# A change to a kernel

A Trainium2 kernel in raw Bass. Each change is traced through the code before it is run; then its result is given, and at the end why.

## The inputs

The reference program's inputs, by name, type and shape:

~~~text
x: float32 [12500, 256]
src: int32 [200000]
dst: int32 [200000]
edge_weight: float32 [200000]
L0_gnn_W1: float32 [256, 256]
L0_gnn_b1: float32 [256]
L0_gnn_W2: float32 [256, 256]
L0_gnn_b2: float32 [256]
L0_ffn_router_w: float32 [8, 256]
L0_ffn_w1: float32 [8, 256, 256]
L0_ffn_b1: float32 [8, 256]
L0_ffn_w2: float32 [8, 256, 256]
L0_ffn_b2: float32 [8, 256]
~~~

## The kernel

This version passes the check below. Parts that the changes do not touch are left out, as marked.

~~~python
from contextlib import ExitStack
import concourse.bass as bass
from concourse import mybir
F32 = mybir.dt.float32
I32 = mybir.dt.int32
U32 = mybir.dt.uint32
ALU = mybir.AluOpType
ACT = mybir.ActivationFunctionType
AX = mybir.AxisListType
P = 128
N, D, NEDGE, NEXP = 12500, 256, 200000, 8
KD = D // P
NB = -(-N // P)
NP = NB * P
LAST = N - (NB - 1) * P
GE = 512
GT = GE // P
R = 4
MR = 5
NI = 98
NG = NI * R
NT = NG * GT
LO, HI = 16, 6
W = LO * HI
GQ = 98
GC = NG // GQ
FULLC = NEDGE // (GQ * GE)
REST = NEDGE - FULLC * GQ * GE
RESTQ, RESTE = REST // GE, REST % GE
PAD = P
DUMMY = PAD + NP
ACCW = DUMMY + P
DTOP, DNONE = NB + 1, NB
EPS = 1e-5
TINY = 1.2e-38
CH = 24
DT = 2
XS = 7
YS = 14
SG = 8
QG = 4
ST = SG * GT
NS = NG // SG
SB = 10
LOW = (W - LO) // LO
OC = NP // LO + LOW
OH = -(-OC // 2)
DENSE = (39,16,12,10)
PH = len(DENSE)
GD = sum(DENSE)
ND = GD * GT
FIRST = [sum(DENSE[:p]) for p in range(PH + 1)]
WTS = (3,4,4,5)
WT = max(WTS)
DW = 128
PIECES = 2
HB = NB // PIECES
KW = WT * HB
HOT = 4
LOWS = 8
TB = 4
FINAL = 2
SHORT = R * (NI - 1) + FINAL - (NG - GD)
PER = [R - 1] * SHORT + [R] * (NI - 1 - SHORT) + [FINAL]
CUM = [sum(PER[:i]) for i in range(NI + 1)]
NG1 = CUM[NI]
NS1 = 98
NSL = max(NS1, NI)
TILES = 4
BLOCKS = 4
GAP = 3
EARLY, AT_SLOT = 3, 89
assert NG1 == NG - GD and 0 < SHORT < NI - 2 and KW <= 512 and NS1 >= NI and GD <= GQ and PIECES * HB == NB and TILES <= HOT
assert NB % 2 == 0 and NG * GE >= NEDGE and FULLC == GC - 1 and R * GT == 16 and NI == NB == YS * (NI // YS) == 2 * NS and NG == NS * SG == GQ * QG and QG == GC
def dense_places():
    tiles, tile_at, block_at, sum_at, n = [], [], [], [], R
    for p, groups in enumerate(DENSE):
        for c in range(PIECES):
            tiles += [(p, c, t) for t in range(FIRST[p] * GT, FIRST[p + 1] * GT)]
            tile_at += [n + t // TILES for t in range(groups * GT)]
            n = tile_at[-1] + 1
            block_at += [n + b // BLOCKS for b in range(HB)]
            n = block_at[-1] + 1
            sum_at.append(n)
            n += GAP
    return tiles, tile_at, block_at, sum_at
TILE, TILE_AT, BLOCK_AT, SUM_AT = dense_places()
assert SUM_AT[-1] < CUM[AT_SLOT + 1]
def build(nc, x, src, dst, ew, gw1, gb1, gw2, gb2, rw, ew1, eb1, ew2, eb2, out):
    ctx = ExitStack()
    def sb(name, shape, dt=F32):
        return ctx.enter_context(nc.sbuf_tensor(name, shape, dt))
    def pb(name):
        return ctx.enter_context(nc.psum_tensor(name, [P, 512], F32))
    def sem(name):
        return ctx.enter_context(nc.semaphore(name))
    ytab = [nc.dram_tensor(f"ytab{l}", [NP + l * P, D], F32).ap() for l in range(2)]
    gtab = nc.dram_tensor("gtab", [4, NG], F32).ap()
    dtab = nc.dram_tensor("dtab", [2, P], F32).ap()
    ptab = nc.dram_tensor("ptab", [1, 1], F32).ap()
    accbuf = sb("accbuf", [P, KD * ACCW])
    accT = accbuf[:, :].rearrange("p (k n) -> p k n", k=KD)
    first_edge = accT[:, 0, 0:PAD]
    valid = accbuf[0:1, PAD + NP:PAD + NP + 2 * P][:, 0:2 * NSL].rearrange("o (l s) -> o l s", l=2)
    small = accbuf[0:1, KD * ACCW - P:KD * ACCW]
    resb = sb("resb", [P, 2 * D])
    b2_last = sb("b2_last", [P, D])
    past = resb[:, 0:ND]
    out_of = sb("out_of", [P, 2 * PH])
    worst = sb("worst", [1, 1])
    wbuf = sb("wbuf", [P, 2 * NEXP * KD * D])
    GW = GC * GE
    def edges_at(n):
        return wbuf[0:GQ, n * GW:(n + 1) * GW].rearrange("q (c e) -> q c e", c=GC)
    dst_f, src_f, ew_g, rel_g = (edges_at(n) for n in range(4))
    dst_i, src_i = dst_f.bitcast(I32), src_f.bitcast(I32)
    at = [0]
    def behind(words, parts=P):
        v = wbuf[0:parts, at[0]:at[0] + words]
        at[0] += words
        return v
    win = behind(QG * HI * GQ, QG * LO).rearrange("l (c s) -> l c s", s=GQ)
    ohbuf = behind(GC * OC)
    onehot = ohbuf.rearrange("q (c n) -> q c n", c=GC)
    cols = ohbuf[0:W, 0:OC]
    assert at[0] <= 3 * GW
    at[0] = 3 * GW
    winT = behind(GC * W, GQ)
    degT = behind(P, NB)
    mean2, dif, sq = behind(NB), behind(NB), behind(NB)
    lnscale, lnbias, lnsc_f, lnbi_f = behind(NB), behind(NB), dif, sq
    zeros = behind(3 * W)
    assert at[0] <= 4 * GW and GC * OC <= GC * 2 * OH
    mat = wbuf[:, 0:DW * HB]
    mat_nodes = mat.rearrange("p (h d) -> p h d", d=DW)
    at[0] = DW * HB
    key_s = [behind(KW) for u in range(HOT)]
    low_s = [behind(P) for u in range(LOWS - 3)]
    iota_k = behind(KW)
    assert at[0] <= 4 * GW
    w1_s = wbuf[:, 0:NEXP * KD * D].rearrange("p (e k n) -> p e k n", e=NEXP, k=KD)
    w2_s = wbuf[:, NEXP * KD * D:].rearrange("p (e k n) -> p e k n", e=NEXP, k=KD)
    work = sb("work", [P, 11 * D])
    at2 = [0]
    def tile(words):
        v = work[:, at2[0]:at2[0] + words]
        at2[0] += words
        return v
    x2, tok, free, lin = tile(D), tile(D), tile(D), tile(D)
    tokS = [tile(KD * P).rearrange("p (k n) -> p k n", k=KD) for u in range(2)]
    front = [tile(D) for u in range(2)]
    hS = tile(2 * KD * P).rearrange("p (u k n) -> p u k n", u=2, k=KD)
    aggS = tile(KD * P).rearrange("p (k n) -> p k n", k=KD)
    assert at2[0] == 11 * D
    hS2 = work[:, 8 * D:10 * D]
    rows_in = [x2, free, hS2[:, 0:D], hS2[:, D:2 * D]]
    low_t, key_t = work[:, 5 * D:5 * D + ND], [work[:, 8 * D - ND:8 * D], past]
    low_s += [work[:, 5 * D + ND:5 * D + ND + P], b2_last[:, 0:P], b2_last[:, P:2 * P]]
    assert 2 * ND + P <= 3 * D
    assert len(rows_in) == TB
    at2[0] = 0
    def row(words):
        return tile(words)[0:1, :]
    rows = row(4 * NG).rearrange("o (t g) -> o t g", t=4)
    one = row(1)
    xcum = row(NG + 1)
    taken = row(2 * (NSL + 1)).rearrange("o (l s) -> o l s", l=2)
    slotf = row(5 * NSL).rearrange("o (t s) -> o t s", t=5)
    plain = row(1)
    assert at2[0] <= 11 * D
    srcT = sb("srcT", [P, NT], I32)
    relT = sb("relT", [P, NT])
    ewT = sb("ewT", [P, NT])
    msg = sb("msg", [P, MR * GT, D])
    sel = sb("sel", [P, R * GT, W])
    msgw = msg[:, :, :].rearrange("p c n -> p (c n)")
    loT, hiT, dstT = msgw[:, 0:NT], msgw[:, NT:2 * NT], msgw[:, 2 * NT:3 * NT]
    NH = NB // 2
    stats = msgw[:, 3 * NT:3 * NT + NH * 6].rearrange("p (b t) -> p b t", t=6)
    minus_mean, square_sum = (msgw[:, 3 * NT + (6 + n) * NH:3 * NT + (7 + n) * NH] for n in range(2))
    lo_i, hi_i = loT.bitcast(I32), hiT.bitcast(I32)
    y1 = msg[:, 0:YS, :]
    selw = sel[:, :, :].rearrange("p c w -> p (c w)")
    onelo = selw[:, 0:2 * DT * P].rearrange("p (h k n) -> p h k n", h=2, k=DT)
    onehi = selw[:, 2 * DT * P:2 * DT * (P + NB)].rearrange("p (h k n) -> p h k n", h=2, k=DT)
    wlo = selw[:, 0:2 * ST * LO].rearrange("p (h k n) -> p h k n", h=2, k=ST)
    whi = selw[:, 2 * ST * LO:2 * ST * (LO + HI)].rearrange("p (h k n) -> p h k n", h=2, k=ST)
    xidx = sb("xidx", [P, GT], I32)
    xrel = sb("xrel", [P, GT])
    ident = sb("ident", [P, P])
    iota = sb("iota", [P, P])
    gmin = sb("gmin", [GQ, GC])
    gmax = sb("gmax", [GQ, GC])
    ints = sb("ints", [GQ, GC], I32)
    gbase = sb("gbase", [GQ, GC])
    gextra = sb("gextra", [GQ, GC])
    gcol = sb("gcol", [GQ, GC])
    tbase = sb("tbase", [1, NG], I32)
    textra = sb("textra", [1, NG + 1], I32)
    tgeneral = sb("tgeneral", [1, 1], I32)
    tslot = sb("tslot", [1, 5, NSL], I32)
    tmat = sb("tmat", [1, ND], I32)
    tcol = sb("tcol", [1, PH], I32)
    is_plain = sb("is_plain", [P, 1])
    dinv = sb("dinv", [P, NB + 2])
    gw = [sb(f"gw{l}", [P, KD, D]) for l in range(2)]
    gb = [sb(f"gb{l}", [P, D]) for l in range(2)]
    rwT = sb("rwT", [P, KD, NEXP])
    b1_s = sb("b1_s", [P, NEXP, KD])
    b2_s = [*(gw[l][:, k, :] for l in range(2) for k in range(KD)), gb[0], lin, free, b2_last]
    xS = [sb(f"xS{u}", [P, D]) for u in range(2)]
    yS = xS
    unread = [t.rearrange("p (k n) -> p k n", k=KD) for t in (xS[1][:, :], b2_s[-1][:, :])]
    h1, h1T = tok, tokS[0]
    res = [resb[:, u * D:(u + 1) * D] for u in range(2)]
    rw_s, b1_r = res[0][0:NEXP, :], res[1][0:NEXP * KD, 0:P]
    st1 = sb("st1", [P, 6])
    mv1 = sb("mv1", [P, 2])
    var1 = sb("var1", [P, 1])
    halfi = sb("halfi", [P, 1], I32)
    rs = sb("rs", [P, 1])
    nt1 = sb("nt1", [P, 1])
    nt2 = sb("nt2", [P, 1])
    lg = sb("lg", [P, NEXP])
    top = sb("top", [P, 8])
    topi = sb("topi", [P, 8], U32)
    topf = sb("topf", [P, 2])
    gap = sb("gap", [P, 1])
    th = sb("th", [P, 1])
    wts = sb("wts", [P, 2])
    pick = sb("pick", [P, NEXP])
    comb = [sb(f"comb{u}", [P, NEXP]) for u in range(2)]
    part = [pb(f"part{i}") for i in range(2)]
    psG, psT = pb("psG"), pb("psT")
    psH = [pb(f"psH{i}") for i in range(2)]
    psY = [pb(f"psY{i}") for i in range(2)]
    y1banks = [*part, psG, *psH, *psY]
    wbanks, cbanks = [*part, psG, *psY], part
    degs, degsT = psT[0:NB, LOW * LO:LOW * LO + P], psT[:, 3 * W:3 * W + NB]
    wide = [*part, *psH]
    ps_first, ps_out = part[0][:, 0:ND], part[0][0:1, 384:384 + P]
    assert ND <= 384
    def sums_of(l, n):
        return wide[n % len(wide)] if l == 0 else part[n % 2]
    ps_lin = psG[:, 0:D]
    ps_tab, ps_h1, ps_y2 = psG[:, D:2 * D], psT[:, 0:D], psT[:, D:2 * D]
    ps_tok, ps_lg = psT[:, 0:D], psT[:, D:D + NEXP]
    held = {e: sem(f"held_{n}") for e, n in ((nc.vector, "dve"), (nc.scalar, "act"), (nc.tensor, "pe"), (nc.sync, "sp"), (nc.gpsimd, "pool"))}
    def hold(eng):
        eng.sem_inc(held[eng], 1)
    s_pads = sem("s_pads")
    s_dst = sem("s_dst")
    s_ew = sem("s_ew")
    s_src = sem("s_src")
    s_rel = sem("s_rel")
    s_srcf = sem("s_srcf")
    s_const = sem("s_const")
    s_spare = sem("s_spare")
    s_wts = sem("s_wts")
    s_experts = sem("s_experts")
    s_chain = sem("s_chain")
    s_gout = sem("s_gout")
    s_grow = sem("s_grow")
    s_gready = sem("s_gready")
    s_edgeT = sem("s_edgeT")
    s_edgeC = sem("s_edgeC")
    s_tables = sem("s_tables")
    s_digits = sem("s_digits")
    s_onelo = sem("s_onelo")
    s_onehi = sem("s_onehi")
    s_hieq = sem("s_hieq")
    s_degT = sem("s_degT")
    s_degmm = sem("s_degmm")
    s_wlo = sem("s_wlo")
    s_wheq = sem("s_wheq")
    s_whi = sem("s_whi")
    s_wmm = sem("s_wmm")
    s_win = sem("s_win")
    s_iota = sem("s_iota")
    s_onehot = sem("s_onehot")
    s_winT = sem("s_winT")
    s_winC = sem("s_winC")
    s_cols = sem("s_cols")
    s_colsA = sem("s_colsA")
    s_colsD = sem("s_colsD")
    s_deg = sem("s_deg")
    s_stats = sem("s_stats")
    s_mean = sem("s_mean")
    s_square = sem("s_square")
    s_gcol = sem("s_gcol")
    s_rwt = sem("s_rwt")
    s_x = [sem(f"s_xin{j}") for j in range(NB // XS)]
    s_std = sem("s_std")
    s_var = sem("s_var")
    s_dinv = sem("s_dinv")
    s_dtab = sem("s_dtab")
    s_edges = sem("s_edges")
    s_ends = sem("s_ends")
    s_past = sem("s_past")
    s_iotak = sem("s_iotak")
    s_plain = sem("s_plain")
    s_hot = sem("s_hot")
    s_lowt = sem("s_lowt")
    s_apart = sem("s_apart")
    s_low = sem("s_low")
    s_outer = sem("s_outer")
    s_mat = sem("s_mat")
    s_rowsin = [sem(f"s_rowsin{r}") for r in range(TB)]
    s_block = sem("s_block")
    s_dense = sem("s_dense")
    s_y1 = sem("s_y1")
    s_y1T = sem("s_y1T")
    s_y1C = sem("s_y1C")
    s_y1out = [sem(f"s_y1out{i}") for i in range(YS)]
    s_msg = [sem(f"s_msg{r}") for r in range(MR)]
    s_sel = sem("s_sel")
    s_part = sem("s_part")
    s_added = sem("s_added")
    s_xfree = [sem(f"s_xfree{l}") for l in range(2)]
    s_xidx = [sem(f"s_xidx{l}") for l in range(2)]
    s_xmsg = [sem(f"s_xmsg{l}") for l in range(2)]
    s_xsel = [sem(f"s_xsel{l}") for l in range(2)]
    s_xpart = [sem(f"s_xpart{l}") for l in range(2)]
    s_xdone = [sem(f"s_xdone{l}") for l in range(2)]
    s_agg = [sem(f"s_agg{l}") for l in range(2)]
    s_lin = [sem(f"s_lin{l}") for l in range(2)]
    s_linD = [sem(f"s_linD{l}") for l in range(2)]
    s_h1 = sem("s_h1")
    s_h1T = sem("s_h1T")
    s_h1C = sem("s_h1C")
    s_tab = sem("s_tab")
    s_y2 = sem("s_y2")
    s_y2T = sem("s_y2T")
    s_y2C = sem("s_y2C")
    s_y2out = sem("s_y2out")
    s_xl = [sem(f"s_xl{u}") for u in range(2)]
    s_x2 = sem("s_x2")
    s_ln = sem("s_ln")
    s_tok = sem("s_tok")
    s_tokT = sem("s_tokT")
    s_tokC = sem("s_tokC")
    s_front = sem("s_front")
    s_lg = sem("s_lg")
    s_lgD = sem("s_lgD")
    s_gap = sem("s_gap")
    s_th = sem("s_th")
# ... lines 347 to 355 left out
    def words(eng, ap, n, low, high, why="they were worked out of node numbers below N, within these bounds"):
        _, v = nc.values_load_multi_w_load_instructions(ap, engines=[eng.engine], min_val=low, max_val=high,
                                                        skip_runtime_bounds_check_because=why)
        return v[0:n]
    def general(eng):
        return words(eng, tgeneral[0:1, 0:1], 1, 0, 1)[0]
    def bases_at(eng, group, n):
        return words(eng, tbase[0:1, group:group + n], n, PAD - (W - LO), DUMMY - LO)
    C1, E1, C2, E2, ROW = range(5)
    def slot_word(eng, t, k):
        low, high = {C1: (PAD, DUMMY), E1: (0, NB + 1), C2: (PAD, DUMMY), E2: (0, NB + 1), ROW: (0, N - P)}[t]
        return words(eng, tslot[0:1, t, k - 1:k], 1, low, high)[0]
    class Slot:
        def __init__(self, k, u, pair=None, col=None, entry=None, row=None):
            self.k, self.u, self.pair = k, u, (k + u) // 2 if pair is None else pair
            self.col, self.entry, self.row = col, entry, row
    def late(eng, l, body):
        def places(n):
            if isinstance(n, int) and n == 0 and l == 1:
                return dict(col=PAD + N - P, entry=DTOP, row=N - P)
            c = n * -P + (NB - 1) * P
            return dict(col=c + PAD, entry=n * -1 + (NB - 1), row=c)
        slots = (NS1, NI)[l]
        for n in range(2):
            body(Slot(slots + 1 + n, (slots + 1 + n) % 2, **places(n)))
        with eng.Fori(1, NB // 2) as j:
            for u in range(2):
                body(Slot(j * 2 + (slots + 1 + u), (slots + 1 + u) % 2, pair=j + (NI // 2 + 1), **places(j * 2 + u)))
    def wait(eng, s, count):
        if not isinstance(count, int):
            eng.wait_ge(s, count)
        elif count > 0:
            eng.wait_ge(s, count)
    def stand(eng, slot):
        if not isinstance(slot.k, int):
            hold(eng)
    NTR = 4 * GC
    def xblock(b, n=P):
        return accT[0:n, :, PAD + b * P:PAD + (b + 1) * P]
    turns = [(a, c) for c in range(GC) for a in range(2)] + [(a, c) for a in (2, 3) for c in range(GC)]
    @block.sync
# ... lines 397 to 410 left out
        def further(l):
            with sp.Fori(0, NG) as g:
                sp.wait_ge(s_xfree[l], g + 1)
                hold(sp)
                sp.dma_start(xidx[:, :], srcT[:, bass.ds(g * GT, GT)]).then_inc(s_xidx[l], 16)
        def store_y2(s):
            sp.wait_ge(s_y2, s.k)
            wait(sp, s_y2out, s.k * 16 - 16)
            stand(sp, s)
            sp.dma_start(ytab[1][bass.ds(s.col - PAD, P), :], yS[s.u][:, :]).then_inc(s_y2out, 16)
        def load_x2(s):
            wait(sp, s_x2, s.k - 2)
            stand(sp, s)
            sp.dma_start(xS[s.u][:, :], x[bass.ds(s.row, P), :]).then_inc(s_xl[s.u], 16)
        def store_out(s):
            sp.wait_ge(s_yadd, s.k * NEXP)
            wait(sp, s_out, s.k * 16 - 16)
            stand(sp, s)
            sp.dma_start(out[bass.ds(s.row, P), :], res[s.u][:, :]).then_inc(s_out, 16)
        def both(s):
            load_x2(s)
            store_out(s)
        def load_rows(j):
            wait(sp, s_block, j - TB + 1)
            b = j % NB
            sp.dma_start(rows_in[j % TB], ytab[0][b * P:(b + 1) * P, :]).then_inc(s_rowsin[j % TB], 16)
# ... lines 437 to 468 left out
    def _(pool):
        pool.memset(ident[:, :], 0.0).then_inc(s_const, 1)
        pool.iota(iota[:, :], [[1, P]], base=0, channel_multiplier=0, allow_small_or_imprecise_dtypes=True).then_inc(s_const, 1)
        pool.wait_ge(s_const, 2)
        pool.affine_select(out=ident[:, :], in_=ident[:, :], compare_op=ALU.not_equal, fill=1.0, base=0,
# ... lines 474 to 476 left out
        for t in range(NS):
# ... lines 478 to 482 left out
            if 2 * SB <= t < 2 * SB + GC:
                pool.wait_ge(s_edgeC, NTR)
                pool.iota(onehot[:, t - 2 * SB, :], [[1, OC]], base=0, channel_multiplier=0,
                          allow_small_or_imprecise_dtypes=True).then_inc(s_iota, 1)
        pool.iota(iota_k, [[1, KW]], base=0, channel_multiplier=0, allow_small_or_imprecise_dtypes=True).then_inc(s_iotak, 1)
        pool.wait_ge(s_tables, 1)
        with pool.If(general(pool) > 0):
# ... lines 490 to 521 left out
    def _(act):
# ... lines 523 to 540 left out
        def means(i):
            b = 2 * i + 1
            act.wait_ge(s_x[b // XS], XS * 16)
            wait(act, s_mean, i)
            act.activation(unread[0], xblock(b), ACT.Copy, scale=-1.0 / D,
                           accum_out=minus_mean[:, i:i + 1]).then_inc(s_mean, 1)
        def squares(i):
            act.wait_ge(s_mean, i + 1)
            wait(act, s_square, i)
            act.activation(unread[1], xblock(2 * i + 1), ACT.Square, bias=minus_mean[:, i:i + 1],
                           accum_out=square_sum[:, i:i + 1]).then_inc(s_square, 1)
# ... lines 552 to 590 left out
        def sums(l, s):
            wait(act, s_lin[l], s.k - 1)
            if l == 0:
                wait(act, s_y2C, s.k - 2)
            stand(act, s)
            act.activation(aggS[:, :, :], accT[:, :, bass.ds(s.col, P)], ACT.Copy).then_inc(s_agg[l], 1)
        def hidden1(s):
            act.wait_ge(s_h1T, s.k)
            wait(act, s_tab, s.k - 1)
            stand(act, s)
            act.activation(h1T[:, :, :], ps_h1.rearrange("p (k n) -> p k n", k=KD), ACT.Copy).then_inc(s_h1C, 1)
        def table2(s):
            act.wait_ge(s_tab, s.k)
            wait(act, s_y2out, (s.k - 2) * 16)
            wait(act, s_y2T, s.k - 2)
            stand(act, s)
            act.activation(yS[s.u][:, :], ps_tab, ACT.Copy).then_inc(s_y2, 1)
        def back(s, taken):
            act.wait_ge(s_y2T, s.k)
            act.wait_ge(s_agg[0], taken)
            stand(act, s)
            act.activation(accT[:, :, bass.ds(s.col, P)], ps_y2.rearrange("p (k n) -> p k n", k=KD), ACT.Copy).then_inc(s_y2C, 1)
        def token(s):
            act.wait_ge(s_tokT, s.k)
            wait(act, s_h, (s.k - 2) * NEXP)
            wait(act, s_lg, s.k - 2)
            stand(act, s)
            act.activation(tokS[s.u][:, :, :], ps_tok.rearrange("p (k n) -> p k n", k=KD), ACT.Copy).then_inc(s_tokC, 1)
        def tanh(s):
            act.wait_ge(s_gap, s.k)
            wait(act, s_comb, s.k - 1)
            stand(act, s)
            act.activation(th[:, :], gap[:, :], ACT.Tanh, scale=0.5).then_inc(s_th, 1)
        def gelu(s, e):
            act.wait_ge(s_h, (s.k - 1) * NEXP + e + 1)
            wait(act, s_y, (s.k - 1) * NEXP + e - 1)
            stand(act, s)
            for m in range(KD):
                g = act.activation(hS[:, e % 2, m, :], psH[e % 2][:, m * P:(m + 1) * P], ACT.Gelu, bias=b1_s[:, e, m:m + 1])
            g.then_inc(s_gelu, 1)
        def late0(s):
            sums(0, s)
            hidden1(s)
            table2(s)
            back(s, s.k)
        def late1(s):
            sums(1, s)
            token(s)
            tanh(s)
            for e in range(NEXP):
                gelu(s, e)
# ... lines 642 to 644 left out
        def lows(n):
            tiles = [b for b, at_n in enumerate(TILE_AT) if at_n == n]
            for b in tiles:
                wait(act, s_outer, b - LOWS + 1)
                act.activation(low_s[b % LOWS], iota[:, :], ACT.Abs, bias=low_t[:, TILE[b][2]:TILE[b][2] + 1]).then_inc(s_apart, 1)
            for b in tiles:
                act.wait_ge(s_apart, b + 1)
                act.activation(low_s[b % LOWS], low_s[b % LOWS], ACT.Relu, scale=-1.0, bias=iota[:, 1:2]).then_inc(s_low, 1)
        act.wait_ge(s_lowt, 1)
        for n in range(CUM[1] + 1):
# ... lines 655 to 703 left out
    def _(pe):
# ... lines 705 to 720 left out
        def window_columns(c):
            if c == 0:
                pe.wait_ge(s_edgeC, NTR)
                pe.wait_ge(s_win, len(wbanks))
            wait(pe, s_winC, c - 1)
            for k in range(HI):
                t = pe.transpose(psH[c % 2][0:GQ, k * QG * LO:(k + 1) * QG * LO], win[:, c * HI + k, :], ident[0:QG * LO, 0:QG * LO])
            t.then_inc(s_winT, 1)
        def node_columns(c):
            pe.wait_ge(s_winC, c + 1)
            pe.wait_ge(s_onehot, c + 1)
            if c == 0:
                pe.wait_ge(s_past, 3)
            for u in range(2):
                to = min(OC, (u + 1) * OH)
                m = pe.matmul(cbanks[u][0:W, 0:to - u * OH], winT[:, c * W:(c + 1) * W], onehot[0:GQ, c, u * OH:to],
                              start=(c == 0), stop=(c == GC - 1))
            return m
        turn(0)
        turn(1)
        for t in range(NS):
# ... lines 742 to 752 left out
            if t == 2 * SB + 8:
                pe.wait_ge(s_edges, 1)
                pe.wait_ge(s_edgeC, 1)
                pe.wait_ge(s_win, 1)
                pe.matmul(ps_first, first_edge, relT[:, 0:ND], start=True, stop=True).then_inc(s_ends, 1)
            if t == 2 * SB + 17:
                pe.wait_ge(s_past, 1)
# ... lines 760 to 774 left out
        pe.wait_ge(s_colsD, 1)
        pe.matmul(psT[0:NB, 0:3 * W], cols[:, 0:NB], zeros[0:W, :], start=True, stop=False, skip_group_check=True)
        last_m = P // LO - 1 + LOW
        for m in range(last_m + 1):
            t = pe.matmul(psT[0:NB, m * LO:m * LO + W], cols[:, m:m + (NB - 1) * (P // LO) + 1:P // LO], ident[0:W, 0:W],
                          start=False, stop=m == last_m, skip_group_check=True)
        t.then_inc(s_deg, 1)
        def deg_step(j, h, first, last):
            pe.wait_ge(s_onelo, j * 2 + h + 1)
            pe.wait_ge(s_onehi, j * 2 + h + 1)
            for k in range(DT):
                m = pe.matmul(degs, onehi[:, h, k, :], onelo[:, h, k, :], start=first and k == 0,
                              stop=last and k == DT - 1, skip_group_check=True)
            m.then_inc(s_degmm, 1)
        pe.wait_ge(s_tables, 1)
# ... lines 790 to 806 left out
        def sums(l, s):
            pe.wait_ge(s_agg[l], s.k)
            wait(pe, s_linD[l], s.k - 1)
            if l == 0:
                wait(pe, s_y2, s.k - 1)
            stand(pe, s)
            for k in range(KD):
                if l == 0:
                    m = pe.matmul(ps_lin, aggS[:, k, :], gw[0][:, k, :], start=(k == 0), stop=(k == KD - 1))
                else:
                    m = pe.transpose(ps_lin[:, k * P:(k + 1) * P], aggS[:, k, :], ident[:, :])
            m.then_inc(s_lin[l], 1)
        def turn_h1(s):
            pe.wait_ge(s_h1, s.k)
            wait(pe, s_y2C, s.k - 1)
            stand(pe, s)
            for k in range(KD):
                t = pe.transpose(ps_h1[:, k * P:(k + 1) * P], h1[:, k * P:(k + 1) * P], ident[:, :])
            t.then_inc(s_h1T, 1)
        def table2(s):
            pe.wait_ge(s_h1C, s.k)
            pe.wait_ge(s_linD[0], s.k)
            stand(pe, s)
            for k in range(KD):
                m = pe.matmul(ps_tab, h1T[:, k, :], gw[1][:, k, :], start=(k == 0), stop=(k == KD - 1))
            m.then_inc(s_tab, 1)
        def turn_y2(s):
            pe.wait_ge(s_y2, s.k)
            wait(pe, s_y2C, s.k - 1)
            stand(pe, s)
            for k in range(KD):
                t = pe.transpose(ps_y2[:, k * P:(k + 1) * P], yS[s.u][:, k * P:(k + 1) * P], ident[:, :])
            t.then_inc(s_y2T, 1)
        def turn_tok(s):
            pe.wait_ge(s_tok, s.k)
            wait(pe, s_tokC, s.k - 1)
            wait(pe, s_lgD, s.k - 1)
            stand(pe, s)
            for k in range(KD):
                t = pe.transpose(psT[:, k * P:(k + 1) * P], tok[:, k * P:(k + 1) * P], ident[:, :])
            t.then_inc(s_tokT, 1)
        def logits(s):
            pe.wait_ge(s_tokC, s.k)
            wait(pe, s_lgD, s.k - 1)
            stand(pe, s)
            for k in range(KD):
                m = pe.matmul(ps_lg, tokS[s.u][:, k, :], rwT[:, k, :], start=(k == 0), stop=(k == KD - 1))
            m.then_inc(s_lg, 1)
        def hidden(s, e):
            if e == 0:
                pe.wait_ge(s_tokC, s.k)
            wait(pe, s_gelu, (s.k - 1) * NEXP + e - 1)
            stand(pe, s)
            for m in range(KD):
                for k in range(KD):
                    mm = pe.matmul(psH[e % 2][:, m * P:(m + 1) * P], w1_s[:, e, k, m * P:(m + 1) * P], tokS[s.u][:, k, :],
                                   start=(k == 0), stop=(k == KD - 1))
            mm.then_inc(s_h, 1)
        def project(s, e):
            pe.wait_ge(s_gelu, (s.k - 1) * NEXP + e + 1)
            wait(pe, s_yadd, (s.k - 1) * NEXP + e - 1)
            stand(pe, s)
            for m in range(KD):
                mm = pe.matmul(psY[e % 2][:, 0:D], hS[:, e % 2, m, :], w2_s[:, e, m, :], start=(m == 0), stop=(m == KD - 1))
            mm.then_inc(s_y, 1)
        def products(slot, tile0, sel0):
            for h in range(KD):
                for j in range(GT):
                    m = pe.matmul(slot[:, h * W:(h + 1) * W], msg[:, tile0 + j, h * P:(h + 1) * P], sel[:, sel0 + j, :],
                                  start=(j == 0), stop=(j == GT - 1))
            return m
        def group(l, n):
            q = l * NG1 + n
            r = q % R
            m = q % MR
            pe.wait_ge(s_msg[m], (q // MR + 1) * (16 * GT))
            pe.wait_ge(s_sel, q + 1)
            if l == 1:
                pe.wait_ge(s_added, q - 1)
            products(sums_of(l, n), m * GT, r * GT).then_inc(s_part, 1)
        def further(l):
            def windows(x0, x1):
                with pe.Fori(x0, x1) as n:
                    pe.wait_ge(s_xsel[l], n + 1)
                    hold(pe)
                    products(part[0], 0, 0).then_inc(s_xpart[l], 1)
            whole = GD if l == 0 else 0
            if whole:
                with pe.Fori(0, whole) as g:
                    x0, x1 = words(pe, textra[0:1, bass.ds(g, 2)], 2, 0, NG * (NP // W + 1), why=None)
                    pe.wait_ge(s_xmsg[l], g * (16 * GT) + 16 * GT)
                    hold(pe)
                    windows(x0 + g, x1 + g + 1)
                    hold(pe)
            with pe.Fori(whole, NG) as g:
                x0, x1 = words(pe, textra[0:1, bass.ds(g, 2)], 2, 0, NG * (NP // W + 1), why=None)
                pe.wait_ge(s_xmsg[l], g * (16 * GT) + 16 * GT)
                hold(pe)
                with pe.If(x1 > x0):
                    windows(x0 + whole, x1 + whole)
                hold(pe)
        def late0(s):
            sums(0, s)
            turn_h1(s)
            table2(s)
            turn_y2(s)
        def late1(s):
            sums(1, s)
            turn_tok(s)
            logits(s)
            for e in range(NEXP):
                hidden(s, e)
                if e:
                    project(s, e - 1)
            project(s, NEXP - 1)
        def outer(b):
            pe.wait_ge(s_hot, b + 1)
            pe.wait_ge(s_low, b + 1)
            wait(pe, s_mat, b - 1)
            n = WTS[TILE[b][0]] * HB
            pe.matmul(psY[b % 2][:, 0:n], low_s[b % LOWS], key_s[b % HOT][:, 0:n], start=True, stop=True).then_inc(s_outer, 1)
        def dense(j):
            b = j % HB
            if b == 0:
                pe.wait_ge(s_mat, sum(place <= BLOCK_AT[j] for place in TILE_AT))
            pe.wait_ge(s_rowsin[j % TB], (j // TB + 1) * 16)
            for k in range(KD):
                m = pe.matmul(psY[k][:, 0:DW], rows_in[j % TB][:, k * P:(k + 1) * P], mat[:, b * DW:(b + 1) * DW],
                              start=b == 0, stop=b == HB - 1)
            m.then_inc(s_block, 1)
        def group1(n):
            group(0, n)
            for b, at_n in enumerate(TILE_AT):
                if at_n == n:
                    outer(b)
            for j, at_n in enumerate(BLOCK_AT):
                if at_n == n:
                    dense(j)
        s = None
        for i in range(NS1 + 1):
            last, s = s, Slot(i, i % 2) if i else None
            if i < NI:
                for n in range(CUM[i], min(CUM[i] + 2, CUM[i + 1])):
                    group1(n)
            if s:
                sums(0, s)
            if last:
                turn_y2(last)
            if i < NI:
                for n in range(CUM[i] + 2, CUM[i + 1]):
                    group1(n)
            if s:
                turn_h1(s)
                table2(s)
        turn_y2(s)
        with pe.If(general(pe) > 0):
            further(0)
            late(pe, 0, late0)
            pe.wait_ge(s_y2C, NS1 + NB)
        pe.wait_ge(s_y2C, NS1)
        last = None
        for i in range(NI + 2):
            s = Slot(i, i % 2) if 0 < i <= NI else None
            g = i < NI
            if last:
                if last.k == 1:
                    pe.wait_ge(s_experts, 32)
                hidden(last, 0)
                hidden(last, 1)
            if g:
                group(1, R * i)
            if last:
                project(last, 0)
                hidden(last, 2)
            if s:
                sums(1, s)
            if last:
                project(last, 1)
                hidden(last, 3)
                project(last, 2)
                hidden(last, 4)
            if g:
                group(1, R * i + 1)
            if last:
                project(last, 3)
                hidden(last, 5)
                project(last, 4)
                hidden(last, 6)
            if g:
                group(1, R * i + 2)
            if s:
                turn_tok(s)
            if last:
                project(last, 5)
                hidden(last, 7)
            if s:
                logits(s)
            if last:
                project(last, 6)
            if g:
                group(1, R * i + 3)
            if last:
                project(last, 7)
            last = s
        with pe.If(general(pe) > 0):
            further(1)
            late(pe, 1, late1)
    @block.vector
    def _(v):
        n_chain = [0]
        def link(ins):
            n_chain[0] += 1
            ins.then_inc(s_chain, 1)
            v.wait_ge(s_chain, n_chain[0])
        v.memset(dst_i[:, FULLC, :], N - 1)
        v.memset(src_i[:, FULLC, :], 0)
        v.memset(ew_g[:, FULLC, :], 0.0)
        v.memset(xblock(NB - 1), 0.0)
        v.memset(xS[0][:, :], 0.0).then_inc(s_pads, 1)
        v.memset(one, 1.0)
        v.memset(dinv[:, NB:NB + 2], 0.0)
        v.memset(taken[0:1, :, 0:1], 0.0)
        v.memset(xcum[0:1, 0:1], 0.0)
        for l in range(2):
            v.sem_inc(s_xfree[l], 1)
        v.wait_ge(s_dst, 48)
# ... lines 1033 to 1042 left out
        def digits(numbers, low, tiles=slice(0, NT), by_number=False):
            link(v.tensor_copy(hi_i[:, tiles], numbers[:, tiles]))
            to, frm = lo_i[:, tiles], hi_i[:, tiles]
            if by_number:
                to = to.rearrange("p (s k r) -> p s k r", k=GT, r=QG)
                frm = frm.rearrange("p (s r k) -> p s k r", k=GT, r=QG)
            link(v.tensor_scalar(to, frm, 2 ** low - 1, None, ALU.bitwise_and))
            v.tensor_copy(loT[:, tiles], lo_i[:, tiles])
            link(v.tensor_scalar(hi_i[:, tiles], hi_i[:, tiles], low, None, ALU.arith_shift_right))
            link(v.tensor_copy(hiT[:, tiles], hi_i[:, tiles]))
        def one_hot(out, n, digit, t, tiles):
            return v.tensor_tensor(out, iota[:, 0:n].unsqueeze(1).broadcast_to([P, tiles, n]),
                                   digit[:, bass.ds(t, tiles)].unsqueeze(2).broadcast_to([P, tiles, n]), ALU.is_equal)
        def ends():
            link(v.tensor_reduce(gmin[:, :], dst_f, axis=AX.X, op=ALU.min))
            link(v.tensor_tensor(gextra[:, :], gbase[:, :], gmin[:, :], ALU.subtract))
            link(v.tensor_scalar(gextra[:, :], gextra[:, :], float(W - 1), None, ALU.add))
            link(v.tensor_copy(ints[:, :], gextra[:, :]))
            link(v.tensor_scalar(ints[:, :], ints[:, :], 5, None, ALU.arith_shift_right))
            link(v.tensor_copy(gextra[:, :], ints[:, :]))
            link(v.tensor_scalar(gextra[:, :], gextra[:, :], 683.0, None, ALU.mult))
            link(v.tensor_copy(ints[:, :], gextra[:, :]))
            link(v.tensor_scalar(ints[:, :], ints[:, :], 11, None, ALU.arith_shift_right))
            link(v.tensor_copy(gextra[:, :], ints[:, :]))
            v.sem_inc(s_gout, 3)
# ... lines 1068 to 1146 left out
        def statistics(i):
            v.wait_ge(s_x[2 * i // XS], XS * 16)
            v.bn_stats(stats[:, i, :], xblock(2 * i)).then_inc(s_stats, 1)
        LAG = 4
        chunks = have = 0
        for t in range(NS):
            h = t % 2
            if (t + 1) * ST > have:
                v.wait_ge(s_edgeC, 2 * chunks + 1)
                chunks += 1
                upto = chunks * GQ * GT // (QG * GT) * (QG * GT)
                digits(relT, LO.bit_length() - 1, slice(have, upto), True)
                have = upto
            wait(v, s_wmm, t - 1)
# ... lines 1161 to 1241 left out
        def selection(q):
            g, r = NG - 1 - (q if q < NG1 else q - NG1), q % R
            wait(v, s_part, q - R + 1)
            for j in range(GT):
                t = v.tensor_scalar(sel[:, r * GT + j, :], iota[:, 0:W], relT[:, g * GT + j:g * GT + j + 1],
                                    ewT[:, g * GT + j:g * GT + j + 1], ALU.is_equal, ALU.mult)
            t.then_inc(s_sel, 1)
        def add(q, base):
            v.wait_ge(s_part, q + 1)
            wait(v, s_added, q)
            to = accT[:, :, bass.ds(base, W)]
            sums = sums_of(0, q) if q < NG1 else sums_of(1, q - NG1)
            v.tensor_tensor(to, to, sums[:, 0:KD * W].rearrange("p (k w) -> p k w", k=KD), ALU.add).then_inc(s_added, 1)
        def further(l):
            def windows(g, base, x0, x1):
                with v.Fori(x0, x1) as n:
# ... lines 1258 to 1266 left out
                    at_col = v.snap(base - (n - x0) * W).with_bounds(min_val=0, max_val=DUMMY - LO)
                    to = accT[:, :, bass.ds(at_col, W)]
                    v.tensor_tensor(to, to, part[0][:, 0:KD * W].rearrange("p (k w) -> p k w", k=KD), ALU.add)
                    v.drain()
            def begin(g):
                x0, x1 = words(v, textra[0:1, bass.ds(g, 2)], 2, 0, NG * (NP // W + 1), why=None)
                return words(v, tbase[0:1, bass.ds(g, 1)], 1, PAD - (W - LO), DUMMY - LO)[0], x0, x1
            def end(g):
                hold(v)
                v.wait_ge(s_xmsg[l], g * (16 * GT) + 16 * GT)
                hold(v)
                v.sem_inc(s_xfree[l], 1)
# ... lines 1279 to 1295 left out
        class Chain:
            def __init__(self, s):
                self.s, self.at, self.n = s, (s.k - 1) * CH, 0
            def __call__(self, ins):
                self.n += 1
                ins.then_inc(s_ln, 1)
                v.wait_ge(s_ln, self.at + self.n)
                stand(v, self.s)
            def end(self):
                assert self.n < CH
                v.sem_inc(s_ln, CH - self.n)
        def linear(l, s):
            v.wait_ge(s_lin[l], s.k)
            stand(v, s)
            v.scalar_tensor_tensor((lin, x2)[l][:, :], ps_lin, dinv[:, bass.ds(s.entry, 1)], gb[l][:, :], ALU.mult, ALU.add)\
                .then_inc(s_linD[l], 1)
        def hidden1(s):
            v.wait_ge(s_linD[0], s.k)
            wait(v, s_h1T, s.k - 1)
            stand(v, s)
            v.tensor_scalar(h1[:, :], lin[:, :], 0.0, dinv[:, bass.ds(s.entry, 1)], ALU.max, ALU.mult).then_inc(s_h1, 1)
        def residual(s):
            v.wait_ge(s_linD[1], s.k)
            v.wait_ge(s_xl[s.u], s.pair * 16)
            stand(v, s)
            v.scalar_tensor_tensor(x2[:, :], x2[:, :], 0.0, xS[s.u][:, :], ALU.max, ALU.add).then_inc(s_x2, 1)
        def moments(s, then):
            v.wait_ge(s_x2, s.k)
            stand(v, s)
            then(v.bn_stats(st1[:, :], x2[:, :]))
            then(v.bn_aggr(mv1[:, :], st1[:, :]))
            then(v.tensor_scalar(var1[:, :], mv1[:, 1:2], EPS, None, ALU.add))
            then(v.tensor_scalar(halfi[:, :], var1[:, :].bitcast(I32), 1, None, ALU.arith_shift_right))
            then(v.tensor_scalar(rs[:, :].bitcast(I32), halfi[:, :], -1.0, float(0x5f3759df), ALU.mult, ALU.add))
        def newton(s, then):
            then(v.tensor_scalar(nt1[:, :], rs[:, :], rs[:, :], var1[:, :], ALU.mult, ALU.mult))
            then(v.tensor_scalar(nt2[:, :], nt1[:, :], -0.5, 1.5, ALU.mult, ALU.add))
            then(v.tensor_tensor(rs[:, :], rs[:, :], nt2[:, :], ALU.mult))
        def token(s):
            wait(v, s_tokT, s.k - 1)
            stand(v, s)
            v.tensor_scalar(tok[:, :], x2[:, :], mv1[:, 0:1], rs[:, :], ALU.subtract, ALU.mult).then_inc(s_tok, 1)
        def start_sum(s):
            v.wait_ge(s_tok, s.k)
            stand(v, s)
            v.tensor_tensor(front[s.u][:, :], x2[:, :], tok[:, :], ALU.add).then_inc(s_front, 1)
        def router(s, then):
            v.wait_ge(s_lg, s.k)
            stand(v, s)
            v.tensor_copy(lg[:, :], ps_lg).then_inc(s_lgD, 1)
            v.wait_ge(s_lgD, s.k)
            stand(v, s)
            then(v.max(top[:, :], lg[:, :]))
            v.tensor_tensor(gap[:, :], top[:, 0:1], top[:, 1:2], ALU.subtract).then_inc(s_gap, 1)
            then(v.max_index(topi[:, :], top[:, :], lg[:, :]))
            then(v.tensor_copy(topf[:, :], topi[:, 0:2]))
        def weights(s, then):
            v.wait_ge(s_th, s.k)
            stand(v, s)
            v.tensor_scalar(wts[:, 0:1], th[:, :], 0.5, 0.5, ALU.mult, ALU.add)
            then(v.tensor_scalar(wts[:, 1:2], th[:, :], -0.5, 0.5, ALU.mult, ALU.add))
            v.tensor_scalar(pick[:, :], iota[:, 0:NEXP], topf[:, 0:1], wts[:, 0:1], ALU.is_equal, ALU.mult)
            then(v.tensor_scalar(comb[s.u][:, :], iota[:, 0:NEXP], topf[:, 1:2], wts[:, 1:2], ALU.is_equal, ALU.mult))
            v.tensor_tensor(comb[s.u][:, :], comb[s.u][:, :], pick[:, :], ALU.add).then_inc(s_comb, 1)
        def share(s, e, biases_before):
            v.wait_ge(s_y, (s.k - 1) * NEXP + e + 1)
            wait(v, s_yadd, (s.k - 1) * NEXP + e)
            v.wait_ge(s_bias, (s.k - 1) * NEXP + biases_before)
            if e == NEXP - 1:
                wait(v, s_out, (s.k - 2) * 16)
            stand(v, s)
            v.scalar_tensor_tensor((front if e < NEXP - 1 else res)[s.u][:, :], psY[e % 2][:, 0:D], comb[s.u][:, e:e + 1],
                                   front[s.u][:, :], ALU.mult, ALU.add).then_inc(s_yadd, 1)
        def bias(s, e, shares_before):
            if e == 0:
                v.wait_ge(s_comb, s.k)
                v.wait_ge(s_front, s.k)
            else:
                v.wait_ge(s_bias, (s.k - 1) * NEXP + e)
            if shares_before:
                v.wait_ge(s_yadd, (s.k - 1) * NEXP + shares_before)
            stand(v, s)
            v.scalar_tensor_tensor(front[s.u][:, :], b2_s[e][:, :], comb[s.u][:, e:e + 1], front[s.u][:, :],
                                   ALU.mult, ALU.add).then_inc(s_bias, 1)
        def late0(s):
            linear(0, s)
            hidden1(s)
        def late1(s):
            then = Chain(s)
            linear(1, s)
            residual(s)
            moments(s, then)
            for _ in range(3):
                newton(s, then)
            token(s)
            start_sum(s)
            router(s, then)
            weights(s, then)
            then.end()
            for e in range(NEXP):
                bias(s, e, 0)
            for e in range(NEXP):
                share(s, e, NEXP)
        v.wait_ge(s_wts, 6 * 16)
        v.wait_ge(s_y1C, NB // 2 + XS)
        for r in range(R):
            selection(r)
        link(v.tensor_scalar(low_t.bitcast(I32), srcT[:, 0:ND], P - 1, None, ALU.bitwise_and))
        link(v.tensor_copy(low_t, low_t.bitcast(I32)))
        v.tensor_scalar(low_t, low_t, -1.0, None, ALU.mult).then_inc(s_lowt, 1)
        high = key_t[0]
        link(v.tensor_scalar(high.bitcast(I32), srcT[:, 0:ND], P.bit_length() - 1, None, ALU.arith_shift_right))
        link(v.tensor_copy(high, high.bitcast(I32)))
        for p in range(PH):
            tiles = slice(FIRST[p] * GT, FIRST[p + 1] * GT)
            link(v.scalar_tensor_tensor(key_t[1][:, tiles], high[:, tiles], float(WTS[p]), key_t[1][:, tiles], ALU.mult, ALU.add))
        link(v.tensor_scalar(high, high, float(HB), float(HB * D), ALU.is_ge, ALU.mult))
        link(v.tensor_tensor(key_t[0], high, key_t[1], ALU.add))
        for p in range(PH):
            tiles = slice(FIRST[p] * GT, FIRST[p + 1] * GT)
            link(v.tensor_scalar(key_t[1][:, tiles], key_t[0][:, tiles], float(HB * (D + WTS[p])), None, ALU.subtract))
        v.wait_ge(s_iotak, 1)
        v.wait_ge(s_plain, 32)
        link(v.memset(mat, 0.0))
        def hot(b):
            p, c, t = TILE[b]
            n = WTS[p] * HB
            wait(v, s_outer, b - HOT + 1)
            v.tensor_scalar(key_s[b % HOT][:, 0:n], iota_k[:, 0:n], key_t[c][:, t:t + 1], ewT[:, t:t + 1],
                            ALU.is_equal, ALU.mult).then_inc(s_hot, 1)
        def to_matrix(b, place):
            width = WTS[TILE[b][0]]
            v.wait_ge(s_outer, b + 1)
            wait(v, s_mat, b)
            to = mat_nodes[:, :, bass.ds(place, width)]
            v.tensor_tensor(to, to, psY[b % 2][:, 0:width * HB].rearrange("p (h d) -> p h d", d=width), ALU.add).then_inc(s_mat, 1)
        def dense_sums(n, column):
            v.wait_ge(s_block, (n + 1) * HB)
            for k in range(KD):
                to = accT[:, k, bass.ds(column, DW)]
                t = v.scalar_tensor_tensor(to, psY[k][:, 0:DW], is_plain[:, 0:1], to, ALU.mult, ALU.add)
            t.then_inc(s_dense, 1)
            if n + 1 < PH * PIECES:
                link(v.memset(mat, 0.0))
        for i in range(NI):
            s = Slot(i, i % 2, entry=slot_word(v, E1, i)) if i else None
            bases = bases_at(v, NG - CUM[i + 1], PER[i])
            for r in range(PER[i]):
                q = CUM[i] + r
                built = [b for b, n in enumerate(TILE_AT) if n == q]
                if built:
                    t = TILE[built[0]][2]
                    places = words(v, tmat[0:1, t:t + len(built)], len(built), 0, DW - WTS[TILE[built[0]][0]])
                add(q, bases[PER[i] - 1 - r])
                for b in built:
                    to_matrix(b, places[b - built[0]])
                if q + R < NG1:
                    selection(q + R)
                if s and r == min(1, PER[i] - 1):
                    linear(0, s)
                    hidden1(s)
                for n, at_n in enumerate(SUM_AT):
                    if at_n == q:
                        dense_sums(n, words(v, tcol[0:1, n // PIECES:n // PIECES + 1], 1, PAD, DUMMY)[0])
                for b, n in enumerate(TILE_AT):
                    if n - 1 == q:
                        hot(b)
        for k in range(NI, NS1 + 1):
            s = Slot(k, k % 2, entry=slot_word(v, E1, k))
            linear(0, s)
            hidden1(s)
        with v.If(general(v) > 0):
            further(0)
            late(v, 0, late0)
            v.wait_ge(s_y2C, NS1 + NB)
        for r in range(R):
            selection(NG1 + r)
        v.wait_ge(s_y2C, NS1)
        v.wait_ge(s_dtab, 32)
        last = None
        for i in range(NI + 2):
            s = Slot(i, i % 2, entry=slot_word(v, E2, i)) if 0 < i <= NI else None
            bases = bases_at(v, NG - (i + 1) * R, R) if i < NI else None
            then = Chain(s) if s else None
            def turn(r):
                if bases:
                    q = NG1 + i * R + r
                    add(q, bases[R - 1 - r])
                    if q + R < NG1 + NG:
                        selection(q + R)
            if last:
                if last.k == 1:
                    v.wait_ge(s_b2, NEXP * 16)
                for e in range(4):
                    bias(last, e, 0)
            turn(0)
            if last:
                share(last, 0, 4)
            if s:
                linear(1, s)
                residual(s)
            if last:
                share(last, 1, 4)
            if s:
                moments(s, then)
            if last:
                share(last, 2, 4)
            if s:
                newton(s, then)
            turn(1)
            if last:
                share(last, 3, 4)
            if s:
                newton(s, then)
                newton(s, then)
                token(s)
            if last:
                share(last, 4, 4)
                bias(last, 4, 5)
                bias(last, 5, 5)
            if s:
                start_sum(s)
            turn(2)
            if last:
                share(last, 5, 6)
            if s:
                router(s, then)
            if last:
                share(last, 6, 6)
                bias(last, 6, 7)
                bias(last, 7, 7)
            turn(3)
            if s:
                weights(s, then)
                then.end()
            if last:
                share(last, 7, 8)
            last = s
        with v.If(general(v) > 0):
            further(1)
            late(v, 1, late1)
    ctx.close()
_INS = ["x", "src", "dst", "edge_weight", "L0_gnn_W1", "L0_gnn_b1", "L0_gnn_W2", "L0_gnn_b2",
        "L0_ffn_router_w", "L0_ffn_w1", "L0_ffn_b1", "L0_ffn_w2", "L0_ffn_b2"]
def kernel(**inputs):
# ... lines 1541 to 1545 left out
    for name in _INS:
        a = np.ascontiguousarray(inputs[name])
        arrays[f"in_{name}"] = a
        args.append(nc.dram_tensor(f"in_{name}", a.shape, mybir.dt.from_np(a.dtype), kind="ExternalInput").ap())
    out = nc.dram_tensor("out", [N, D], F32, kind="ExternalOutput").ap()
    build(nc, *args, out)
    r = run_bass_kernel_spmd(nc, [arrays], core_ids=[0])
    return r.results[0]["out"]
~~~

## The check

Each version is built for the chip and then run in the instruction-level simulator with its race detector on. The run must end, and the outputs must be finite and agree with the reference within bounds. A version can fail by a data race, a semaphore race, a deadlock, NaN or inf, wrong values, a read of memory that it has not written, or a refusal by the build. The simulator fills memory that was never written with NaN and refuses most reads of bytes that still belong to an earlier tile.

## Change 1, to the kernel above

~~~diff
--- before.py
+++ after.py
@@ -57,6 +57,7 @@
 HB = NB // PIECES
 KW = WT * HB
 HOT = 4
+OUTERS = 4
 LOWS = 8
 TB = 4
 FINAL = 2
@@ -238,6 +239,8 @@
     wbanks, cbanks = [*part, psG, *psY], part
     degs, degsT = psT[0:NB, LOW * LO:LOW * LO + P], psT[:, 3 * W:3 * W + NB]
     wide = [*part, *psH]
+    outer_ps = [psY[u % 2][:, u // 2 * D:u // 2 * D + KW] for u in range(OUTERS)]
+    assert KW <= D
     ps_first, ps_out = part[0][:, 0:ND], part[0][0:1, 384:384 + P]
     assert ND <= 384
     def sums_of(l, n):
@@ -922,9 +925,9 @@
         def outer(b):
             pe.wait_ge(s_hot, b + 1)
             pe.wait_ge(s_low, b + 1)
-            wait(pe, s_mat, b - 1)
+            wait(pe, s_mat, b - OUTERS + 1)
             n = WTS[TILE[b][0]] * HB
-            pe.matmul(psY[b % 2][:, 0:n], low_s[b % LOWS], key_s[b % HOT][:, 0:n], start=True, stop=True).then_inc(s_outer, 1)
+            pe.matmul(outer_ps[b % OUTERS][:, 0:n], low_s[b % LOWS], key_s[b % HOT][:, 0:n], start=True, stop=True).then_inc(s_outer, 1)
         def dense(j):
             b = j % HB
             if b == 0:
@@ -1428,7 +1431,7 @@
             v.wait_ge(s_outer, b + 1)
             wait(v, s_mat, b)
             to = mat_nodes[:, :, bass.ds(place, width)]
-            v.tensor_tensor(to, to, psY[b % 2][:, 0:width * HB].rearrange("p (h d) -> p h d", d=width), ALU.add).then_inc(s_mat, 1)
+            v.tensor_tensor(to, to, outer_ps[b % OUTERS][:, 0:width * HB].rearrange("p (h d) -> p h d", d=width), ALU.add).then_inc(s_mat, 1)
         def dense_sums(n, column):
             v.wait_ge(s_block, (n + 1) * HB)
             for k in range(KD):
~~~

### Trace

1. The diff, in order.
 - Adds `OUTERS = 4`.
 - Adds `outer_ps`, four views: u=0 is `psY[0][:, 0:245]`, u=1 is `psY[1][:, 0:245]`, u=2 is `psY[0][:, 256:501]`, u=3 is `psY[1][:, 256:501]`. It also adds an assert `KW <= D`.
 - `outer` on TensorE waits `s_mat` at b-3 instead of b-1, and writes `outer_ps[b % 4]`.
 - `to_matrix` on VectorE reads `outer_ps[b % 4]` instead of `psY[b % 2]`.

2. Shapes. HB = 98/2 = 49, WT = 5, KW = 245, so the assert 245 <= 256 holds. The upper view ends at 501, inside the 512 fp32 of one bank. n is 147, 196 or 245, so every `[:, 0:n]` fits. The matmul keeps an SBUF stationary operand, an SBUF moving operand and a PSUM output. `to_matrix` has one PSUM input. The operands are legal.

3. Do reader and writer pick the same slot? Both use b % OUTERS with the same b, and n equals `width * HB` for that tile. `to_matrix(b)` waits `s_outer` at b+1. Values match.

4. Is a view overwritten before it is read? `outer(4)` reuses view 0 and waits `s_mat >= 1`, that is `to_matrix(0)` done. `outer(5)` waits 2, and `outer(155)` waits 152, which covers tile 151. `s_mat` grows only through `to_matrix`, each instance of which waits `wait(v, s_mat, b)`, so the count is exact. Reuse of the same bytes is ordered.

5. Does `start=True` for the upper half harm the lower half? The Trainium skill's PSUM page says the first-matmul flag clears written bits over the whole bank, not data. Each outer product is a single matmul with start and stop, so no partial sum depends on the bits. Values survive.

6. Places. `TILE_AT` gives four tiles to each place: 4,4,4,4 for tiles 0..3, then 5 for tiles 4..7. Each piece of a phase has groups * 4 tiles, so every place holds b = 4m..4m+3. In `group1(4)`, TensorE issues group 4's products and then outers 0, 1, 2, 3. Their `s_mat` waits are -3, -2, -1 and 0; `wait` emits none of them. Under the old line, `outer(2)` waited `s_mat >= 1`, and `outer(3)` waited 2.

7. Can `outer(2)` run while `to_matrix(0)` reads? `outer(2)` writes `psY[0]` columns 256:403 (n=147) on all 128 partitions, since `low_s` has P columns. `to_matrix(0)` reads `psY[0]` columns 0:147 on 128 partitions. The bytes differ, but bank and quadrants are the same. The PSUM page says a TensorE write and a VectorE read in one bank and quadrant at once collide even at disjoint columns, so this pair needs an ordering.

8. Could another wait order it by having TensorE trail VectorE? `outer(2)` waits `s_hot >= 3`. `hot(2)` is issued by VectorE at q=3, under `if n - 1 == q`, ahead of `add(4, ...)` and `to_matrix(0)` at q=4. That count is therefore available before `to_matrix(0)` starts. `s_low >= 3` comes from ScalarE, whose `lows` waits `s_outer` at b-7, `s_apart` and `s_lowt`, none of which involves `s_mat`. Group 4's `s_sel` and `s_msg` waits precede all four outers and stand on earlier work. The order does not come from this side.

9. Could VectorE trail TensorE instead? `to_matrix(0)` waits `s_outer >= 1`, met when `outer(0)` ends. `add(4, ...)` waits `s_part >= 5`, and group 4 is before the outers. Nothing asks for `s_outer >= 3`. Neither direction is ordered, so `outer(2)`, issued right behind `outer(0)` and `outer(1)`, may write bank `psY[0]` while VectorE reads it.

10. A middle trip: outers 80..83. `outer(82)` waits `s_mat >= 79`, so tiles 0..78 are added; tile 80 is not included. `to_matrix(80)` waits only `s_outer >= 81`. The same pair recurs on `psY[0]`, and 83 against 81 on `psY[1]`. The last place behaves alike: `outer(b)` against `to_matrix(b-2)` for each second half of a place.

11. Across a place: `outer(4)` needs `s_hot >= 5`, and `hot(4)` is issued at q=4 behind `to_matrix(3)`. Its explicit `s_mat >= 1` leaves tile 2 in the same bank uncovered, but issue order alone is not a completion order. This adds at most a further instance.

12. Remaining users of `psY`. `dense` at b=0 waits `s_mat` for the count of all tiles placed so far, so both halves have been read. After `dense_sums`, the next piece's `hot` comes at `SUM_AT` + 2, behind `link(v.memset(mat, 0.0))`, and that link follows both reads of `psY` with a wait on `s_chain`. No new column is read there.

13. Deadlock: the TensorE wait only loosened, and `hot`'s `s_outer` wait is as before. No cycle is added.

14. Weighing: values, space and slot reuse hold. The first fault met is the unordered access to one PSUM bank, `outer(2)` writing and `to_matrix(0)` reading, repeated at every place. The forecast is a PSUM bank conflict reported as a data race.

Verdict before the run: it fails with a data race (chance of passing: 5 in 100).

### Result

The version failed with a data race.

~~~text
PsumBankConflict: PSUM bank conflict (core 0): DVE READ(psY0) and the earlier PE WRITE(psY0) both use PSUM bank 6, partitions 0-31, and nothing orders them: the earlier instruction is PE instruction #747 and engine DVE is only synchronized with PE instructions through #745.
Prior Instruction I-24473 :  PE Matmult wait:S[s_low]>=3 out=[dt.float32@psY0_set+256:[[512, 128], [1, 147]]] in=[dt.float32@wbuf_set+6762:[[8192, 128], [1, 147]], dt.float32@wbuf_set+7508:[[8192, 128], [1, 128]]] start_tensor_calc=True stop_tensor_calc=True tile_size=(128, 128) tile_position=(0, 0)  update:S[s_outer]++1
Current Instruction I-47362 : DVE TensorTensor out=[dt.float32@wbuf_set:R[DVE_tmp_47365][[8192, 128], [128, 49], [1, 3]]] in=[dt.float32@wbuf_set:R[DVE_tmp_47365][[8192, 128], [128, 49], [1, 3]], dt.float32@psY0_set:[[512, 128], [1, 147]]] op=AluOpType.add  update:S[s_mat]++1
~~~

## Trying a fix

Steps 7 to 9 found this: the PE write with `s_low`>=3 at `psY0_set+256` is `outer(2)`, #747; the DVE add is `to_matrix(0)`, synchronized only through #745, `outer(0)`. To be in flight together, a bank's two products need both writes ordered before either read, and both reads before its next write.

~~~diff
--- before.py
+++ after.py
@@ -240,5 +240,5 @@
     degs, degsT = psT[0:NB, LOW * LO:LOW * LO + P], psT[:, 3 * W:3 * W + NB]
     wide = [*part, *psH]
-    outer_ps = [psY[u % 2][:, u // 2 * D:u // 2 * D + KW] for u in range(OUTERS)]
+    outer_ps = [psY[u // 2][:, u % 2 * D:u % 2 * D + KW] for u in range(OUTERS)]
     assert KW <= D
     ps_first, ps_out = part[0][:, 0:ND], part[0][0:1, 384:384 + P]
@@ -926,5 +926,5 @@
             pe.wait_ge(s_hot, b + 1)
             pe.wait_ge(s_low, b + 1)
-            wait(pe, s_mat, b - OUTERS + 1)
+            wait(pe, s_mat, b - b % 2 - OUTERS + 2)
             n = WTS[TILE[b][0]] * HB
             pe.matmul(outer_ps[b % OUTERS][:, 0:n], low_s[b % LOWS], key_s[b % HOT][:, 0:n], start=True, stop=True).then_inc(s_outer, 1)
@@ -1429,5 +1429,5 @@
         def to_matrix(b, place):
             width = WTS[TILE[b][0]]
-            v.wait_ge(s_outer, b + 1)
+            v.wait_ge(s_outer, b - b % 2 + 2)
             wait(v, s_mat, b)
             to = mat_nodes[:, :, bass.ds(place, width)]
~~~

Outers 0 and 1 now share `psY[0]`, 2 and 3 `psY[1]`. `to_matrix(0)` waits for two outers, and `outer(4)` and `outer(5)` wait for `s_mat` 2, so no bank is written while read. Four products can still be outstanding. Every place holds four tiles, so both partners of a pair are issued together and the stricter waits close no cycle. The remaining risk is an order against other `psY` users, whose waits are unchanged. Chance of passing: 92 in 100.

The patched version passed the check.

The run passed, which confirms both orders in the check; the patched version was not run on a chip. The patch cures the fault and keeps four products in flight. It gives up a little overlap: `to_matrix(0)` now waits for `outer(1)` too. The pairs need an even `TILES`, which no assert holds. The three edits were tested only together.

## Why change 1 failed

The Trainium skill's PSUM page states the deciding rule: accesses by two engines to one bank and quadrant must be ordered, even at disjoint columns. Before the change `wait(pe, s_mat, b - 1)` supplied that order, since a bank held one unread product at a time. On a chip the fault could do harm where the two accesses overlap in time: the page reports `PSUM_COLLISION` and wrong data for colliding reads. This kernel on a chip is not run.

The trace in hindsight. Steps 6 to 9 decided it, and they hold.

Step 11 misses an order. The explicit wait of `outer(4)` does not count tile 2, but other waits do cover it: `to_matrix(3)` waits for `s_mat` at 3, so tile 2 has been read before VectorE issues `hot(4)`, and `outer(4)` waits for `s_hot` at 5. That pair is ordered, so it is no further instance. In the patched version tile 2 lies in `psY[1]` and `outer(4)` writes `psY[0]`, so the pair does not arise.

Step 8 rests in part on left-out lines: neither the calls of `lows` for group 4 nor the work that raises `s_msg` is printed. The message bears its conclusion out.

To carry over. When a PSUM bank is split so that more matmul outputs are in flight, check the waits in both directions per bank and quadrant: each write against reads of the other half, and each read against writes still to come there.
